# A change to a kernel

A Trainium2 kernel in raw Bass. Each change is traced through the code before it is run; then its result is given, and at the end why.

## The inputs

From the reference program:

~~~python
kernel_name = 'mk_adj_ffn_d1_adj_r2_523c96'
~~~

The reference program's inputs, by name, type and shape:

~~~text
x: float32 [4096, 512]
adj: float32 [4096, 4096]
L0_gnn_key: float32 [4096, 512]
L0_gnn_value: float32 [4096, 512]
L0_gnn_Wq: float32 [512, 512]
L0_gnn_bq: float32 [512]
L0_gnn_Wk: float32 [512, 512]
L0_gnn_bk: float32 [512]
L0_gnn_Wv: float32 [512, 512]
L0_gnn_bv: float32 [512]
L0_gnn_Wm: float32 [512, 512]
L0_gnn_bm: float32 [512]
L0_ffn_Wg: float32 [512, 8]
L0_ffn_bg: float32 [8]
L0_ffn_We: float32 [8, 512, 512]
L0_ffn_be: float32 [8, 512]
~~~

## The kernel

This version passes the check below. Parts that the changes do not touch are left out, as marked.

~~~python
from contextlib import ExitStack
import concourse.bass as bass
from concourse import mybir
F32 = mybir.dt.float32
F16 = mybir.dt.float16
U32 = mybir.dt.uint32
ALU = mybir.AluOpType
ACT = mybir.ActivationFunctionType
AX_X = mybir.AxisListType.X
P = 128
NEG = -1e9
THRESHOLD = 1e-5
EPS = 1e-5
WS = 16.0
def graph_attention_moe_kernel(nc, x, adj, keyT, valueT, Wq, bq, Wk, bk, Wv, bv, WmT, bm, Wg, bg, WeT, be, outs):
    N, D = x.shape
    E = WeT.shape[0]
    KC = D // P
    T = N // P
# ... lines 20 to 23 left out
    C = N // CW
    MT = CW // P
    HALVES = len(outs)
    TH = T // HALVES
    NH = N // HALVES
    REGION = TH + 1
    DUMMY = E * REGION
# ... lines 31 to 38 stand in the diff
    BEHIND = 4
    ADJ, PTR, SB, LAG = 4, 4, 4, 2
# ... lines 41 to 49 stand in the diff
    WORK = 17922
    ctx = ExitStack()
    with ctx:
        def sb(name, shape, dt):
            return ctx.enter_context(nc.sbuf_tensor(name, shape, dt))
        def sem(name):
            return ctx.enter_context(nc.semaphore(name))
        key_region = sb("key_region", [P, 2 * KC * N], F16)
        val_region = sb("val_region", [P, 2 * T * D], F16)
# ... lines 59 to 65 stand in the diff
        def carve(words):
            at = taken[0]
            taken[0] += words
            assert taken[0] <= WORK, taken
            return work[:, at:at + words]
        foldA = carve(KC * D).bitcast(F16).rearrange("p (h k d) -> p h k d", h=2, k=KC)
# ... lines 72 to 92 left out
        row_hi_part, row_lo_part = row_split[:, 0:D], row_split[:, D:2 * D]
        ynT = carve(KC * P).bitcast(F16).rearrange("p (f n) -> p f n", f=2 * KC)
        x_res = carve(D)
        x1_out = carve(D)
        row_buf = carve(ROW)
# ... lines 98 to 117 stand in the diff
        c_row = sb("c_row", [P, D], F32)
        bq_col = sb("bq_col", [P, KC], F32)
# ... lines 120 to 139 left out
        inv_sum = sb("inv_sum", [P, 1], F32)
# ... lines 141 to 174 left out
        tok_gates = sb("tok_gates", [P, TURN], F32)
        tok_id = lambda b: tok_ids[:, b:b + 1]
        tok_gate = lambda b: tok_gates[:, b:b + 1]
        ps = ctx.enter_context(nc.psum_tensor("ps", [P, 8, 512], F32))
        tr_bank = lambda i: ps[:, i % 4, :]
# ... lines 180 to 185 stand in the diff
        y_bank = lambda b: ps[:, b, :]
        tokT_bank = lambda b: ps[:, 5 + 2 * b, :]
        q_dram = nc.dram_tensor("q_scratch", (T, P, 2 * KC * P), F16, kind="Internal").ap()
        slots = [nc.dram_tensor(f"slots{h}", ((DUMMY + 1) * P, ROW), F32, kind="Internal").ap() for h in range(HALVES)]
        x_tiles = x.rearrange("(t p) d -> t p d", p=P)
        x_groups = x.rearrange("(t p) d -> p t d", p=P)
        keyT_v = keyT.rearrange("(k p) n -> p k n", p=P)
# ... lines 193 to 199 stand in the diff
        consts_ready = sem("consts_ready")
        ident_step = sem("ident_step")
# ... lines 202 to 235 left out
        s_mm = sem("s_mm")
        s_read = sem("s_read")
# ... lines 238 to 243 left out
        p_hi = sem("p_hi")
        p_lo = sem("p_lo")
        pT_loaded = [sem(f"pT_loaded{b}") for b in range(PTR)]
        pv_mm = sem("pv_mm")
        sum_done = sem("sum_done")
        sum_ws_done = sem("sum_ws_done")
        inv_done = sem("inv_done")
# ... lines 251 to 260 stand in the diff
        yvar_done = sem("yvar_done")
# ... lines 262 to 276 left out
        slotted = sem("slotted")
        tables_step = sem("tables_step")
# ... lines 279 to 285 stand in the diff
        tokT_lo = sem("tokT_lo")
        y_mm = sem("y_mm")
# ... lines 288 to 301 stand in the diff
                return self.turn * (TURN // n) + ((self.first - back) // n + 1)
            def added(self, back):
# ... lines 304 to 324 stand in the diff
            for o in range(KC):
                for dst, src in ((wq_raw, Wq), (wk_raw, Wk)):
                    sp.dma_start(dst[:, o, :], src[o * P:(o + 1) * P, :]).then_inc(wqk_loaded[o], 16)
            with nc.allow_non_contiguous_dma(reason="small bias columns"):
# ... lines 329 to 331 left out
                sp.dma_start(bg_all[:, :], bg.rearrange("(a e) -> a e", a=1).to_broadcast([P, E])).then_inc(b_loaded, 16)
# ... lines 333 to 335 left out
            def load_group(g):
                sp.dma_start(val_in, valueT_v[:, :, bass.ds(g * GW, GW)]).then_inc(val_loaded, 16)
                sp.dma_start(x_in, x_groups[:, bass.ds(g * GT, GT), :]).then_inc(x_loaded, 16)
# ... lines 339 to 363 left out
            def settle():
                sp.sem_inc(wait_passed_sp, 1)
            def residual_io(t, h):
                sp.wait_ge(x1_done, t + 1)
                settle()
                sp.dma_start(x_res, x_tiles[t + 1]).then_inc(xres_loaded, 16)
                sp.dma_start(out_tiles[h][t - h * TH], x1_out).then_inc(x1_stored, 16)
            def adjacency(t, c):
                sp.wait_ge(s_read, t * C + c - ADJ + 1)
                settle()
                sp.dma_start(adj_in[:, c % ADJ, :], adj_tiles[t, :, c * CW:(c + 1) * CW]).then_inc(adj_loaded[c % ADJ], 16)
            def turn_probs(t, c):
                sp.wait_ge(p_lo, t * C + c + 1)
                settle()
                if not (is0(t) and c < PTR):
                    sp.wait_ge(pv_mm, t * C + c - PTR + 1)
                settle()
                sp.dma_start_transpose(pT[:, c % PTR, :, :], p_split[:, c, :]).then_inc(pT_loaded[c % PTR], 16)
            def turn_rows(t):
# ... lines 383 to 389 stand in the diff
                adjacency(t, 5)
# ... lines 391 to 396 stand in the diff
                for c in range(ADJ, C):
                    turn_probs(t - 1, c)
                    if not last:
# ... lines 400 to 412 stand in the diff
            for c in range(ADJ, C):
# ... lines 414 to 417 left out
            with sp.Fori(2, TH + 2) as t:
                attend_io(t, 0)
            attend_io(TH + 2, 1)
            pad_regions(0)
# ... lines 422 to 473 stand in the diff
        def _(pool):
            nc.gpsimd.memset(ident[:, :], 0.0).then_inc(ident_step, 1)
            pool.wait_ge(ident_step, 1)
            nc.gpsimd.affine_select(out=ident[:, :], in_=ident[:, :], compare_op=ALU.not_equal, fill=1.0, base=0,
                                    pattern=[[-1, P]], channel_multiplier=1).then_inc(consts_ready, 1)
            for e in range(E):
                last = nc.gpsimd.memset(iota_e[:, e:e + 1], float(e))
            last.then_inc(consts_ready, 1)
# ... lines 482 to 503 left out
            def settle():
                pool.sem_inc(wait_passed_pool, 1)
# ... lines 506 to 509 left out
            def scatter_row(t, h, i):
                if i:
                    pool.wait_ge(slotted, t * 32 + 16)
                else:
                    pool.wait_ge(slot_step, t * SLOT_STEPS + SLOT_STEPS)
                settle()
                nc.gpsimd.tensor_copy(row_gate, gate[:, i:i + 1]).then_inc(gate_put, 1)
                pool.wait_ge(gate_put, t * 2 + i + 1)
                settle()
                nc.gpsimd.indirect_dma_start(
                    out=slots[h], out_offset=bass.IndirectOffsetOnAxis(ap=slots_u[:, i:i + 1], axis=0),
                    in_=row_buf, in_offset=None).then_inc(slotted, 16)
# ... lines 522 to 533 left out
            def add_block(st):
                pool.wait_ge(y_scaled, st.count())
                settle()
                if st.has(1):
                    first = pool.value_load(tab_first[0:1, bass.ds(st.at, 1)], min_val=0, max_val=16)
                if st.has(BEHIND):
                    pool.wait_ge(y_added[(st.first - BEHIND) % RING], st.added(BEHIND))
                    settle()
                for back in range(1, BEHIND):
                    if st.has(back):
# ... lines 544 to 570 stand in the diff
                act.wait_ge(fold_mm, i + 1)
                dst = (foldA if i < KC else foldV)[:, 0, i % KC, :]
                nc.scalar.activation(dst, ps[:, i, :], ACT.Copy, scale=WS).then_inc(fold_hi, 1)
            def split_values(g):
# ... lines 575 to 577 left out
                nc.scalar.activation(vT[:, 0], val_in, ACT.Copy).then_inc(val_hi, 1)
# ... lines 579 to 612 left out
            def exponent(t, c):
# ... lines 614 to 620 left out
                if not is0(t):
                    act.wait_ge(pT_loaded[c % PTR], (t - 1) * 16 * (C // PTR) + 16 * (c // PTR + 1))
                nc.scalar.activation(p_split[:, c, 0:CW], w[:, c * CW:(c + 1) * CW], ACT.Exp,
                                     bias=exp_bias[:, :], scale=1.0 / SS).then_inc(p_hi, 1)
# ... lines 625 to 631 stand in the diff
                exponent(t - 1, 4)
                absolute(t, 1)
                for c in range(5, C):
# ... lines 635 to 644 stand in the diff
            def split_rows(t):
                act.wait_ge(yn_done, t + 1)
                if not is0(t):
                    act.wait_ge(ynT_loaded, t * 16)
                nc.scalar.activation(row_hi_part, yn, ACT.Copy).then_inc(row_hi, 1)
            def gap_exponent(t):
# ... lines 651 to 675 stand in the diff
                    act.wait_ge(y_mm, st.count(YB))
                nc.scalar.activation(tokT[:, st.bank, 0], tokT_bank(st.b2).rearrange("p (k n) -> p k n", k=KC),
                                     ACT.Copy).then_inc(tokT_hi, 1)
            def block_gate(st):
                act.wait_ge(y_biased, st.count())
# ... lines 681 to 707 stand in the diff
            def settle():
                dve.sem_inc(wait_passed, 1)
# ... lines 710 to 712 left out
            for i, col in ((0, bk_col), (1, bv_col)):
                for k in range(KC):
                    last = nc.vector.tensor_scalar(x_wide[i][:, k, :], ones[:, :], col[:, k:k + 1], None, ALU.mult)
            last.then_inc(bias_cols_wide, 1)
            nc.vector.tensor_scalar(wg_split[:, :, 0:E], wg[:, :, :], WS, None, ALU.mult).then_inc(wg_hi, 1)
# ... lines 718 to 738 left out
            def spread(g):
                dve.wait_ge(x_loaded, g * 16 + 16)
                for s in range(GT):
                    last = nc.vector.bn_stats(stats[:, s, :], x_in[:, s, :])
# ... lines 743 to 745 left out
                for s in range(GT):
                    last = nc.vector.bn_aggr(moments[:, s, :], stats[:, s, :])
# ... lines 748 to 824 left out
            def low_half(t, c):
                dve.wait_ge(p_hi, t * C + c + 1)
                nc.vector.tensor_tensor(p_split[:, c, CW:2 * CW], prob[:, c % 2, :], p_split[:, c, 0:CW],
                                        ALU.subtract).then_inc(p_lo, 1)
            def inverse_sum(t):
# ... lines 830 to 832 left out
                nc.vector.tensor_scalar(row_sum_ws[:, :], row_sum[:, :], WS, None, ALU.mult).then_inc(sum_ws_done, 1)
                dve.wait_ge(sum_ws_done, t + 1)
                nc.vector.reciprocal(inv_sum[:, :], row_sum_ws[:, :]).then_inc(inv_done, 1)
                dve.wait_ge(xres_loaded, t * 16 + 16)
                nc.vector.tensor_tensor(x_res, x_res, c_row[:, :], ALU.add).then_inc(xc_done, 1)
            def residual(t):
                dve.wait_ge(xc_done, t + 1)
                dve.wait_ge(inv_done, t + 1)
# ... lines 841 to 847 stand in the diff
                times_adj(0, c)
# ... lines 849 to 851 left out
            def route_stats(t):
                dve.wait_ge(x1_done, t + 1)
                nc.vector.bn_stats(stats[:, 0, :], x1_out).then_inc(ystats_done, 1)
# ... lines 855 to 900 left out
            def route_slots(t):
# ... lines 902 to 904 left out
                for i in range(2):
                    step(nc.vector.tensor_tensor_reduce(out=slot_junk[:, :], in0=pick[:, i, :], in1=slot_of[:, :],
                                                        scale=1.0, scalar=0.0, op0=ALU.mult, op1=ALU.add,
# ... lines 908 to 910 left out
            def tables(h):
# ... lines 912 to 945 left out
                nc.vector.tensor_scalar(tab_first[:, of_half], run_start[:, :], 16.0, None, ALU.mult)
                nc.vector.tensor_scalar(tab_expert[:, of_half], tab_f[:, 1, :], float(E - 1), None, ALU.min
                                        ).then_inc(tables_done, 1)
            def first_slots(h):
                if h:
# ... lines 951 to 957 stand in the diff
                times_adj(t, 0)
                low_half(t - 1, 3)
                mask(t, 0)
                times_adj(t, 1)
                low_half(t - 1, 4)
                mask(t, 1)
                low_half(t - 1, 5)
                low_half(t - 1, 6)
                times_adj(t, 2)
                low_half(t - 1, 7)
                mask(t, 2)
                if h is not None:
# ... lines 970 to 975 stand in the diff
                times_adj(t, 4)
                inverse_sum(t - 1)
# ... lines 978 to 990 stand in the diff
                if h is not None:
                    route_slots(t - 2)
            attend(1)
            dve.wait_ge(pads_ready, 5)
            nc.vector.tensor_copy(tri_half[:, :], tri[:, :]).then_inc(halves_ready, 1)
# ... lines 996 to 1039 stand in the diff
            def block_bias(st):
                e = dve.value_load(tab_expert[0:1, bass.ds(st.at, 1)], min_val=0, max_val=E - 1)
                dve.wait_ge(y_mm, st.count())
                if st.has(2):
# ... lines 1044 to 1078 stand in the diff
            def product(bank, pairs):
                n = len(pairs)
                for k, (st, mv) in enumerate(pairs):
                    nc.tensor.matmul(bank, st[0], mv[0], start=(k == 0), stop=False)
                    nc.tensor.matmul(bank, st[0], mv[1], start=False, stop=False)
                    last = nc.tensor.matmul(bank, st[1], mv[0], start=False, stop=(k == n - 1))
                return last
            def exact(bank, pairs):
                n = len(pairs)
                for k, (st, mv) in enumerate(pairs):
                    last = nc.tensor.matmul(bank, st, mv, start=(k == 0), stop=(k == n - 1))
                return last
            for o in range(KC):
                pe.wait_ge(wqk_loaded[o], 32)
                for i in range(KC):
                    last = nc.tensor.matmul(ps[:, i, :], wq_raw[:, o, i * P:(i + 1) * P], wk_raw[:, o, :],
# ... lines 1095 to 1114 left out
            def project(g):
                def turn(s):
# ... lines 1117 to 1121 left out
                    for k in range(KC):
                        last = nc.tensor.transpose(tr_bank(s)[:, k * P:(k + 1) * P],
# ... lines 1124 to 1146 left out
            def scores(t, c):
                q = q_in
                if is0(t):
                    pe.wait_ge(key_lo, c + 1)
                if isinstance(t, int) and t == 1:
                    q = q_in1
                    if c == 0:
                        pe.wait_ge(q1_loaded, 16)
                elif c == 0:
                    pe.wait_ge(q_loaded, 16 if is0(t) else t * 16)
                if not (is0(t) and c < SB):
                    pe.wait_ge(s_read, t * C + c - SB + 1)
                product(s_bank(c), [((q[:, 0, k, :], q[:, 1, k, :]),
                                     (kT[:, 0, k, c * CW:(c + 1) * CW], kT[:, 1, k, c * CW:(c + 1) * CW]))
# ... lines 1161 to 1175 stand in the diff
                if not is0(t):
                    pe.wait_ge(slot_step, t * SLOT_STEPS)
                for f in range(2 * KC):
                    last = nc.tensor.matmul(gate_bank, ynT[:, f, :], wg_split[:, f % KC, :],
                                            start=(f == 0), stop=(f == 2 * KC - 1))
                last.then_inc(gate_mm, 1)
            def ranks(t):
                pe.wait_ge(pick_step, t * PICK_STEPS + PICK_STEPS)
                nc.tensor.matmul(rank_bank, tri_half[:, :], picked[:, :], start=True, stop=True)
                nc.tensor.matmul(count_bank, ones_half[:, :], picked[:, :], start=True, stop=True).then_inc(rank_mm, 1)
            def attend(t, routes):
                scores(t, 0)
                scores(t, 1)
                for c in range(C):
                    if c >= LAG:
                        times_values(t - 1, c - LAG)
                    elif routes:
                        times_values(t - 2, C + c - LAG)
                    if c == 6 and routes:
                        ranks(t - 2)
                    if c + 2 < C:
                        scores(t, c + 2)
                    if c == 4 and routes:
                        gate_logits(t - 2)
            for c in range(C):
                scores(0, c)
            pe.wait_ge(proj_lo, G * 8)
# ... lines 1203 to 1255 stand in the diff
    import numpy as np
# ... lines 1257 to 1278 left out
~~~

## The check

Each version is built for the chip and then run in the instruction-level simulator with its race detector on. The run must end, and the outputs must be finite and agree with the reference within bounds. A version can fail by a data race, a semaphore race, a deadlock, NaN or inf, wrong values, a read of memory that it has not written, or a refusal by the build. The simulator fills memory that was never written with NaN and refuses most reads of bytes that still belong to an earlier tile.

## Change 1, to the kernel above

~~~diff
--- before.py
+++ after.py
@@ -31,8 +31,9 @@
     BLOCKS = (2 * NH + E * (P - 1)) // P
     SEQ = HALVES * BLOCKS
     TURN = 16
-    EARLY = 23
-    LATE = 7
+    LEAD = 15
+    AHEAD = 2
+    TOKS = 16
     ROW = D + 2
     RING = 8
     YB = 4
@@ -41,9 +42,10 @@
     GATE_STEPS, PICK_STEPS, SLOT_STEPS = 9, 2, 5
     TURNS_AFTER = ((), (0, 1), (2, 3), ())
     TABLE_STEPS = 14
-    assert TURN % RING == 0 and (BLOCKS - EARLY) % TURN == 0 and (BLOCKS - LATE) % TURN == 0 and (T % HALVES) == 0
-    SPLIT_EARLY = C
-    assert SPLIT_EARLY == E and 2 * E - SPLIT_EARLY <= EARLY
+    assert TURN % RING == 0 and TURN == TOKS and (SEQ - 2 * LEAD) % TURN == 0 and (T % HALVES) == 0
+    PIECES = 4
+    WP = D // 2
+    assert E * 2 == TH
     PRIMED = 16
     SS = WS * float(N) ** 0.5
     assert D == 512 and GW == 512 and SS == 1024.0
@@ -59,7 +61,7 @@
         work = sb("work", [P, WORK], F32)
         kT = key_region[:, :].rearrange("p (h k n) -> p h k n", h=2, k=KC)
         v = val_region[:, :].rearrange("p (h t d) -> p h t d", h=2, t=T)
-        we = key_region[:, :].rearrange("p (h e k o) -> p h e k o", h=2, e=E, k=KC)
+        we = key_region[:, :].rearrange("p (e h k o) -> p e h k o", h=2, e=E, k=KC)
         raw = val_region[:, 0:8 * KC * D].bitcast(F32).rearrange("p (w k d) -> p w k d", w=4, k=KC)
         wq_raw, wk_raw, wv_raw, wmT_raw = (raw[:, i] for i in range(4))
         taken = [0]
@@ -98,20 +100,19 @@
         yn, row_id, row_gate = row_buf[:, 0:D], row_buf[:, D:D + 1], row_buf[:, D + 1:D + 2]
         q1_words = carve(KC * P)
         q_in1 = q1_words.bitcast(F16).rearrange("p (h k n) -> p h k n", h=2, k=KC)
+        we_stage = q1_words[:, 0:WP]
+        we_halves = q1_words[:, WP:2 * WP].bitcast(F16).rearrange("p (h o) -> p h o", h=2)
         behind = q1_words[0:1, 0:BLOCKS * E].rearrange("p (b e) -> p b e", b=BLOCKS)
         taken[0] = 0
         be_all = carve(E * D).rearrange("p (e d) -> p e d", e=E)
-        we_odd = carve(KC * D).rearrange("p (k o) -> p k o", k=KC)
         tokT = carve(YB * KC * P).bitcast(F16).rearrange("p (b h k n) -> p b h k n", b=YB, h=2, k=KC)
-        we_even = carve(KC * D).rearrange("p (k o) -> p k o", k=KC)
-        we_in = (we_even, we_odd)
         y_tmp = carve(2 * D).rearrange("p (b d) -> p b d", b=2)
         assert taken[0] <= 12288
         moe_words = val_region[:, :].bitcast(F32)
         y_out = moe_words[:, 0:RING * D].rearrange("p (b d) -> p b d", b=RING)
         tok_in = [work[:, at:at + ROW] for at in range(12288, 12288 + YB * ROW, ROW)]
-        tok_in += [moe_words[:, at:at + ROW] for at in range(RING * D, RING * D + (RING - YB) * ROW, ROW)]
-        assert len(tok_in) == RING and 12288 + YB * ROW <= 14848
+        tok_in += [moe_words[:, at:at + ROW] for at in range(RING * D, RING * D + (TOKS - YB) * ROW, ROW)]
+        assert len(tok_in) == TOKS and 12288 + YB * ROW <= 14848
         ident = sb("ident", [P, P], F32)
         ones = sb("ones", [P, P], F32)
         neg_half = sb("neg_half", [P, GT], F32)
@@ -180,6 +181,7 @@
         mm_bank = lambda i: ps[:, 4 + i % 4, :]
         s_bank = lambda c: ps[:, c % SB, :]
         o_bank = ps[:, 4, :]
+        o_last = ps[:, 3, :]
         gate_bank = ps[:, 6, 0:2 * E]
         rank_bank = ps[:, 6, 32:32 + E]
         count_bank = ps[:, 6, 48:48 + E]
@@ -193,7 +195,8 @@
         valueT_v = valueT.rearrange("(k p) n -> p k n", p=P)
         adj_tiles = adj.rearrange("(t p) n -> t p n", p=P)
         out_tiles = [o.rearrange("(t p) d -> t p d", p=P) for o in outs]
-        weT_v = WeT.rearrange("e (k p) o -> e p k o", p=P)
+        weT_parts = WeT.rearrange("e (a k p) (c o) -> (e a) p k c o", a=2, p=P, c=2)
+        we_dram = nc.dram_tensor("we_halves", (2 * E, P, 2, 2 * D), F16, kind="Internal").ap()
         wqk_loaded = [sem(f"wqk_loaded{o}") for o in range(KC)]
         wvm_loaded = sem("wvm_loaded")
         b_loaded = sem("b_loaded")
@@ -251,10 +254,12 @@
         xc_done = sem("xc_done")
         x1_done = sem("x1_done")
         x1_stored = sem("x1_stored")
-        we_loaded = [sem(f"we_loaded{b}") for b in range(2)]
-        we_hi = sem("we_hi")
-        we_lo = sem("we_lo")
-        be_loaded = sem("be_loaded")
+        piece_loaded = sem("piece_loaded")
+        piece_hi = sem("piece_hi")
+        piece_lo = sem("piece_lo")
+        piece_stored = sem("piece_stored")
+        we_loaded = [sem(f"we_loaded{e}") for e in range(E)]
+        we_ready = sem("we_ready")
         pads_ready = sem("pads_ready")
         ystats_done = sem("ystats_done")
         ymom_done = sem("ymom_done")
@@ -279,7 +284,7 @@
         slots_reset = sem("slots_reset")
         tables_done = sem("tables_done")
         padded = [sem(f"padded{h}") for h in range(HALVES)]
-        tok_loaded = [sem(f"tok_loaded{b}") for b in range(RING)]
+        tok_loaded = [sem(f"tok_loaded{b}") for b in range(TOKS)]
         tok_meta = sem("tok_meta")
         tokT_mm = sem("tokT_mm")
         tokT_hi = sem("tokT_hi")
@@ -288,14 +293,20 @@
         y_biased = sem("y_biased")
         y_scaled = sem("y_scaled")
         y_added = [sem(f"y_added{b}") for b in range(RING)]
-        halves_of_k = (slice(0, KC // 2), slice(KC // 2, KC))
         is0 = lambda g: isinstance(g, int) and g == 0
         isl = lambda g, n: isinstance(g, int) and g == n - 1
         class Step:
-            def __init__(self, first, turn, h):
-                self.first, self.turn, self.h = first, turn, h
-                self.at = first + turn * TURN if not is0(turn) else first
-                self.b2, self.bank, self.b8, self.meta = first % 2, first % YB, first % RING, first % TURN
+            def __init__(self, first, turn=0):
+                self.first, self.turn = first, turn
+                middle = LEAD <= first < SEQ - LEAD
+                self.h = (first - LEAD) % 2 if middle else int(first >= LEAD)
+                if middle:
+                    k = (first - LEAD) // 2 + (0 if self.h else LEAD)
+                else:
+                    k = first if first < LEAD else first - BLOCKS
+                at = k + self.h * BLOCKS
+                self.at = at if is0(turn) else at + turn * (TURN // 2)
+                self.b2, self.bank, self.b8, self.b16 = first % 2, first % YB, first % RING, first % TOKS
             def count(self, back=0):
                 return self.turn * TURN + (self.first - back + 1)
             def uses(self, n, back=0):
@@ -304,21 +315,15 @@
                 return self.uses(RING, back) * 16 + PRIMED
             def has(self, back):
                 return self.first >= back
-        def early_steps():
-            return [Step(s, 0, 0) for s in range(EARLY)]
-        def late_steps():
-            return [Step(BLOCKS + s, 0, 1) for s in range(LATE)]
-        def turn_steps(j, h):
-            return [Step((EARLY, BLOCKS + LATE)[h] + i, j, h) for i in range(TURN)]
-        TURNS = ((BLOCKS - EARLY) // TURN, (BLOCKS - LATE) // TURN)
-        AHEAD = 2
-        MIDDLE = (SEQ - EARLY) // TURN
-        def middle_steps(j):
-            return [Step(EARLY + i, j, None) for i in range(TURN)]
-        def end_steps():
-            return [Step(s, 0, None) for s in range(EARLY + MIDDLE * TURN, SEQ)]
-        def ahead(st):
-            return Step(st.first + AHEAD, st.turn, None)
+            def ahead(self):
+                return Step(self.first + AHEAD, self.turn)
+        def lead_steps():
+            return [Step(s) for s in range(LEAD)]
+        def turn_steps(j):
+            return [Step(LEAD + i, j) for i in range(TURN)]
+        def tail_steps():
+            return [Step(s) for s in range(SEQ - LEAD, SEQ)]
+        TURNS = (SEQ - 2 * LEAD) // TURN
         block = ctx.enter_context(nc.Block())
         @block.sync
         def _(sp):
@@ -383,7 +388,19 @@
                 sp.wait_ge(row_lo, t + 1)
                 settle()
                 sp.dma_start_transpose(ynT, row_split).then_inc(ynT_loaded, 16)
+            def split_piece(i, q):
+                if not (is0(i) and q == 0):
+                    sp.wait_ge(piece_lo, i * PIECES + q)
+                settle()
+                sp.dma_start(we_stage, weT_parts[i, :, q // 2, q % 2, :]).then_inc(piece_loaded, 16)
+            def store_piece(i, q):
+                sp.wait_ge(piece_lo, i * PIECES + q + 1)
+                settle()
+                sp.dma_start(we_dram[i, :, :, q * WP:(q + 1) * WP], we_halves).then_inc(piece_stored, 16)
             def attend_io(t, h=None, last=False):
+                splits = h == 0
+                if splits:
+                    split_piece(t - 2, 0)
                 turn_probs(t - 1, 0)
                 turn_probs(t - 1, 1)
                 adjacency(t, 4)
@@ -391,6 +408,9 @@
                 turn_probs(t - 1, 2)
                 adjacency(t, 6)
                 turn_probs(t - 1, 3)
+                if splits:
+                    store_piece(t - 2, 0)
+                    split_piece(t - 2, 1)
                 if h is not None:
                     residual_io(t - 2, h)
                 adjacency(t, 7)
@@ -400,13 +420,16 @@
                         adjacency(t + 1, c - ADJ)
                     if c == 4 and h is not None:
                         turn_rows(t - 2)
+                    if splits and c in (5, 6, 7):
+                        store_piece(t - 2, c - 4)
+                        if c < 7:
+                            split_piece(t - 2, c - 3)
                 if not last:
                     sp.wait_ge(s_mm, t * C + C)
                     settle()
                     sp.dma_start(q_in, q_dram[t + 1]).then_inc(q_loaded, 16)
             def pad_regions(h):
                 sp.wait_ge(tables_done, h + 1)
-                sp.wait_ge(slotted, 32 * TH * (h + 1))
                 for e in range(E):
                     at = sp.value_load(pad_at[0:1, h, e:e + 1], min_val=0, max_val=(DUMMY - 1) * P)
                     sp.dma_start(slots[h][bass.ds(at, P), :], pad_row[:, :]).then_inc(padded[h], 16)
@@ -422,52 +445,57 @@
             with sp.Fori(TH + 3, T - 1) as t:
                 attend_io(t, 1)
             attend_io(T - 1, 1, last=True)
-            sp.wait_ge(s_read, T * C)
-            sp.dma_start(we_in[0], weT_v[0]).then_inc(we_loaded[0], 16)
-            for c in range(4):
+            for c in range(5):
                 turn_probs(T - 1, c)
-            for b in range(PTR):
-                sp.wait_ge(pT_loaded[b], 16 * (2 * T - 1))
-            sp.dma_start(we_in[1], weT_v[1]).then_inc(we_loaded[1], 16)
-            residual_io(T - 2, 1)
-            turn_probs(T - 1, 4)
+                if c == 3:
+                    residual_io(T - 2, 1)
             turn_rows(T - 2)
-            sp.wait_ge(p_hi, T * C)
-            sp.dma_start(be_all, be.rearrange("(a e) d -> a e d", a=1).to_broadcast([P, E, D])).then_inc(be_loaded, 16)
-            turn_probs(T - 1, 5)
-            turn_probs(T - 1, 6)
-            turn_probs(T - 1, 7)
+            for c in range(5, C):
+                turn_probs(T - 1, c)
             def load_block(st):
-                if st.has(RING):
-                    sp.wait_ge(tokT_mm, st.count(RING))
-                    sp.wait_ge(tok_meta, st.count(RING))
+                if st.has(TOKS):
+                    sp.wait_ge(tokT_mm, st.count(TOKS))
+                    sp.wait_ge(tok_meta, st.count(TOKS))
                 at = sp.value_load(tab_row[0:1, bass.ds(st.at, 1)], min_val=0, max_val=DUMMY * P)
-                sp.dma_start(tok_in[st.b8], slots[st.h][bass.ds(at, P), :]).then_inc(tok_loaded[st.b8], 16)
+                sp.dma_start(tok_in[st.b16], slots[st.h][bass.ds(at, P), :]).then_inc(tok_loaded[st.b16], 16)
+            def expert_ready(e):
+                sp.wait_ge(we_loaded[e], 48)
+                sp.sem_inc(we_ready, 1)
+            lead = lead_steps()
             sp.wait_ge(padded[0], 16 * E)
             for b in range(RING):
                 sp.wait_ge(y_added[b], PRIMED)
+            sp.wait_ge(slotted, 32 * TH)
             sp.wait_ge(bias_done, T)
             sp.wait_ge(s_mm, T * C)
             sp.wait_ge(p_lo, T * C)
             sp.wait_ge(tables_done, 1)
-            for i, st in enumerate(early_steps()):
-                if i == YB:
-                    sp.wait_ge(pv_mm, T * C)
-                    sp.wait_ge(x1_done, T)
-                    sp.dma_start(out_tiles[1][TH - 1], x1_out).then_inc(x1_stored, 16)
-                if i == 6:
-                    turn_rows(T - 1)
+            for st in lead[:YB]:
                 load_block(st)
+            expert_ready(0)
+            sp.wait_ge(pv_mm, T * C)
+            load_block(lead[4])
+            load_block(lead[5])
+            sp.wait_ge(x1_done, T)
+            sp.dma_start(out_tiles[1][TH - 1], x1_out).then_inc(x1_stored, 16)
+            expert_ready(1)
+            turn_rows(T - 1)
+            for st in lead[6:]:
+                load_block(st)
+            expert_ready(2)
             pad_regions(1)
-            with sp.Fori(0, TURNS[0]) as j:
-                for st in turn_steps(j, 0):
+            expert_ready(3)
+            sp.wait_ge(slotted, 32 * T)
+            sp.wait_ge(padded[1], 16 * E)
+            for st in turn_steps(0):
+                load_block(st)
+                if st.first < LEAD + E - 4:
+                    expert_ready(st.first - LEAD + 4)
+            with sp.Fori(1, TURNS) as j:
+                for st in turn_steps(j):
                     load_block(st)
-            sp.wait_ge(padded[1], 16 * E)
-            for st in late_steps():
+            for st in tail_steps():
                 load_block(st)
-            with sp.Fori(0, TURNS[1]) as j:
-                for st in turn_steps(j, 1):
-                    load_block(st)
             for b in range(RING):
                 sp.wait_ge(y_added[b], 16 * len(range(b, SEQ, RING)) + PRIMED)
         @block.gpsimd
@@ -544,27 +572,24 @@
                         pool.wait_ge(y_added[(st.first - back) % RING], first + (st.added(back) - 16))
                         settle()
                 nc.gpsimd.indirect_dma_start(
-                    out=outs[st.h], out_offset=bass.IndirectOffsetOnAxis(ap=tok_id(st.meta), axis=0),
+                    out=outs[st.h], out_offset=bass.IndirectOffsetOnAxis(ap=tok_id(st.b16), axis=0),
                     in_=y_out[:, st.b8, :], in_offset=None, compute_op=ALU.add).then_inc(y_added[st.b8], 16)
             for b in range(RING):
                 pool.wait_ge(y_added[b], PRIMED)
                 settle()
             pool.wait_ge(x1_stored, 16 * TH)
             pool.wait_ge(tables_done, 1)
-            for i, st in enumerate(early_steps()):
+            for st in lead_steps():
                 add_block(st)
-                if i in (10, 13):
-                    scatter_row(T - 1, 1, int(i == 13))
-            with pool.Fori(0, TURNS[0]) as j:
-                for st in turn_steps(j, 0):
-                    add_block(st)
+                if st.first in (6, 8):
+                    scatter_row(T - 1, 1, int(st.first == 8))
             pool.wait_ge(x1_stored, 16 * T)
             pool.wait_ge(tables_done, 2)
-            for st in late_steps():
+            with pool.Fori(0, TURNS) as j:
+                for st in turn_steps(j):
+                    add_block(st)
+            for st in tail_steps():
                 add_block(st)
-            with pool.Fori(0, TURNS[1]) as j:
-                for st in turn_steps(j, 1):
-                    add_block(st)
         @block.scalar
         def _(act):
             for i in range(2 * KC):
@@ -625,7 +650,12 @@
             for c in range(C):
                 absolute(0, c)
             act.wait_ge(q_stored, G * 16)
-            def attend(t, routes):
+            def piece_high(i, q):
+                act.wait_ge(piece_loaded, i * (PIECES * 16) + (q + 1) * 16)
+                if not (is0(i) and q == 0):
+                    act.wait_ge(piece_stored, i * (PIECES * 16) + q * 16)
+                nc.scalar.activation(we_halves[:, 0, :], we_stage, ACT.Copy, scale=WS).then_inc(piece_hi, 1)
+            def attend(t, routes, splits=False):
                 for c in range(4):
                     exponent(t - 1, c)
                 absolute(t, 0)
@@ -635,10 +665,14 @@
                     exponent(t - 1, c)
                 for c in range(2, 4):
                     absolute(t, c)
+                    if splits:
+                        piece_high(t - 2, c - 2)
                 if routes:
                     split_rows(t - 2)
                 for c in range(4, 7):
                     absolute(t, c)
+                    if splits and c > 4:
+                        piece_high(t - 2, c - 3)
                 if routes:
                     gap_exponent(t - 2)
                 absolute(t, 7)
@@ -651,25 +685,33 @@
                 act.wait_ge(gate_step, t * GATE_STEPS + 6)
                 nc.scalar.activation(egap[:, :], gap[:, :], ACT.Exp).then_inc(egap_done, 1)
             attend(1, False)
-            with act.Fori(2, T) as t:
+            with act.Fori(2, TH + 2) as t:
+                attend(t, True, True)
+            with act.Fori(TH + 2, T) as t:
                 attend(t, True)
-            def expert_hi(n):
-                e, ks = n // 2, halves_of_k[n % 2]
-                if n % 2 == 0 and 0 < e < E - 1:
-                    act.wait_ge(we_lo, n)
-                    nc.scalar.dma_start(we_in[(e + 1) % 2], weT_v[e + 1]).then_inc(we_loaded[(e + 1) % 2], 16)
-                act.wait_ge(we_loaded[e % 2], 16 * (e // 2 + 1))
-                nc.scalar.activation(we[:, 0, e, ks], we_in[e % 2][:, ks], ACT.Copy, scale=WS).then_inc(we_hi, 1)
+            def load_expert(e):
+                for a in range(2):
+                    nc.scalar.dma_start(we[:, e, :, 2 * a:2 * a + 2, :].rearrange("p h k o -> p h (k o)"),
+                                        we_dram[2 * e + a]).then_inc(we_loaded[e], 16)
+            def load_bias(e):
+                nc.scalar.dma_start(be_all[:, e, :], be[e:e + 1, :].to_broadcast([P, D])).then_inc(we_loaded[e], 16)
+            act.wait_ge(piece_stored, 16 * PIECES * 2 * E)
+            act.wait_ge(s_mm, T * C)
+            load_expert(0)
+            load_expert(1)
             for c in range(C):
                 exponent(T - 1, c)
-                if c >= 4:
-                    expert_hi(c - 4)
+                if c == 3:
+                    load_expert(2)
                 if c == 6:
                     split_rows(T - 2)
-            for c in range(4, C):
-                expert_hi(c)
-                if c == 5:
-                    gap_exponent(T - 2)
+            act.wait_ge(p_hi, T * C)
+            for e in range(3):
+                load_bias(e)
+            for e in range(3, E):
+                load_expert(e)
+                load_bias(e)
+            gap_exponent(T - 2)
             def block_hi(st):
                 act.wait_ge(tokT_mm, st.count())
                 if st.has(YB):
@@ -681,27 +723,26 @@
                 if st.has(RING):
                     act.wait_ge(y_added[st.b8], st.added(RING))
                 nc.scalar.activation(y_out[:, st.b8, :], y_tmp[:, st.b2, :], ACT.Copy,
-                                     scale=tok_gate(st.meta)).then_inc(y_scaled, 1)
+                                     scale=tok_gate(st.b16)).then_inc(y_scaled, 1)
             for b in range(PTR):
                 act.wait_ge(pT_loaded[b], 16 * 2 * T)
-            for st in early_steps()[:AHEAD]:
+            lead = lead_steps()
+            for st in lead[:AHEAD]:
                 block_hi(st)
-            for i, st in enumerate(early_steps()):
-                if SPLIT_EARLY + i < 2 * E:
-                    expert_hi(SPLIT_EARLY + i)
-                block_hi(ahead(st))
+            for st in lead:
+                block_hi(st.ahead())
                 block_gate(st)
-                if i == 0:
+                if st.first == 0:
                     split_rows(T - 1)
-                if i == 6:
+                if st.first == 4:
                     gap_exponent(T - 1)
-            with act.Fori(0, MIDDLE) as j:
-                for st in middle_steps(j):
-                    block_hi(ahead(st))
+            with act.Fori(0, TURNS) as j:
+                for st in turn_steps(j):
+                    block_hi(st.ahead())
                     block_gate(st)
-            for st in end_steps():
+            for st in tail_steps():
                 if st.first + AHEAD < SEQ:
-                    block_hi(ahead(st))
+                    block_hi(st.ahead())
                 block_gate(st)
         @block.vector
         def _(dve):
@@ -841,7 +882,7 @@
                 dve.wait_ge(pv_mm, t * C + C)
                 if not is0(t):
                     dve.wait_ge(x1_stored, t * 16)
-                nc.vector.scalar_tensor_tensor(x1_out, o_bank, inv_sum[:, :], x_res, ALU.mult,
+                nc.vector.scalar_tensor_tensor(x1_out, o_last if isl(t, T) else o_bank, inv_sum[:, :], x_res, ALU.mult,
                                                ALU.add).then_inc(x1_done, 1)
             row_consts(0)
             for c in range(C):
@@ -951,7 +992,12 @@
                     dve.wait_ge(tables_done, h)
                 nc.vector.tensor_copy(next_slot[:, :], region_start[:, :]).then_inc(slots_reset, 1)
                 dve.wait_ge(slots_reset, h + 1)
+            def piece_low(i, q):
+                dve.wait_ge(piece_hi, i * PIECES + q + 1)
+                nc.vector.scalar_tensor_tensor(we_halves[:, 1, :], we_stage, WS, we_halves[:, 0, :],
+                                               ALU.mult, ALU.subtract).then_inc(piece_lo, 1)
             def attend(t, h=None):
+                splits = h == 0
                 for c in range(3):
                     low_half(t - 1, c)
                 row_consts(t)
@@ -970,6 +1016,8 @@
                     residual(t - 2)
                     route_stats(t - 2)
                 times_adj(t, 3)
+                if splits:
+                    piece_low(t - 2, 0)
                 mask(t, 3)
                 if h is not None:
                     route_rows(t - 2)
@@ -978,13 +1026,19 @@
                 if h is not None:
                     route_low(t - 2, h)
                 mask(t, 4)
+                if splits:
+                    piece_low(t - 2, 1)
                 times_adj(t, 5)
                 mask(t, 5)
+                if splits:
+                    piece_low(t - 2, 2)
                 times_adj(t, 6)
                 mask(t, 6)
                 if h is not None:
                     route_top2(t - 2)
                     route_gates(t - 2)
+                if splits:
+                    piece_low(t - 2, 3)
                 times_adj(t, 7)
                 mask(t, 7)
                 softmax_bias(t)
@@ -996,44 +1050,30 @@
             first_slots(0)
             with dve.Fori(2, TH + 2) as t:
                 attend(t, 0)
+            dve.wait_ge(piece_stored, 16 * PIECES * 2 * E)
             tables(0)
             first_slots(1)
             with dve.Fori(TH + 2, T) as t:
                 attend(t, 1)
-            def expert_lo(n):
-                e, ks = n // 2, halves_of_k[n % 2]
-                dve.wait_ge(we_hi, n + 1)
-                nc.vector.scalar_tensor_tensor(we[:, 1, e, ks].rearrange("p k o -> p (k o)"),
-                                               we_in[e % 2][:, ks].rearrange("p k o -> p (k o)"), WS,
-                                               we[:, 0, e, ks].rearrange("p k o -> p (k o)"),
-                                               ALU.mult, ALU.subtract).then_inc(we_lo, 1)
             for c in range(5):
                 low_half(T - 1, c)
             residual(T - 2)
             route_stats(T - 2)
             low_half(T - 1, 5)
-            expert_lo(0)
             route_rows(T - 2)
             low_half(T - 1, 6)
-            expert_lo(1)
             route_low(T - 2, 1)
             low_half(T - 1, 7)
-            expert_lo(2)
             inverse_sum(T - 1)
-            expert_lo(3)
-            expert_lo(4)
             route_top2(T - 2)
-            expert_lo(5)
             route_gates(T - 2)
-            expert_lo(6)
             route_slots(T - 2)
-            expert_lo(7)
             def block_lo(st):
-                dve.wait_ge(tok_loaded[st.b8], st.uses(RING) * 16)
+                dve.wait_ge(tok_loaded[st.b16], st.uses(TOKS) * 16)
                 if st.has(TURN):
                     dve.wait_ge(y_added[st.b8], st.added(TURN))
-                nc.vector.tensor_copy(tok_id(st.meta), tok_in[st.b8][:, D:D + 1])
-                nc.vector.tensor_copy(tok_gate(st.meta), tok_in[st.b8][:, D + 1:D + 2]).then_inc(tok_meta, 1)
+                nc.vector.tensor_copy(tok_id(st.b16), tok_in[st.b16][:, D:D + 1])
+                nc.vector.tensor_copy(tok_gate(st.b16), tok_in[st.b16][:, D + 1:D + 2]).then_inc(tok_meta, 1)
                 dve.wait_ge(tokT_hi, st.count())
                 nc.vector.tensor_tensor(tokT[:, st.bank, 1], tokT_bank(st.b2).rearrange("p (k n) -> p k n", k=KC),
                                         tokT[:, st.bank, 0], ALU.subtract).then_inc(tokT_lo, 1)
@@ -1044,35 +1084,33 @@
                     dve.wait_ge(y_scaled, st.count(2))
                 nc.vector.scalar_tensor_tensor(y_tmp[:, st.b2, :], y_bank(st.bank), 1.0 / WS, be_all[:, e, :],
                                                ALU.mult, ALU.add).then_inc(y_biased, 1)
-            for st in early_steps()[:AHEAD]:
+            lead = lead_steps()
+            for st in lead[:AHEAD]:
                 block_lo(st)
             residual(T - 1)
             route_stats(T - 1)
-            dve.wait_ge(be_loaded, 16)
             dve.wait_ge(tables_done, 1)
-            for i, st in enumerate(early_steps()):
-                if SPLIT_EARLY + i < 2 * E:
-                    expert_lo(SPLIT_EARLY + i)
-                block_lo(ahead(st))
-                if i == 0:
+            for st in lead:
+                block_lo(st.ahead())
+                if st.first == 0:
                     route_rows(T - 1)
                 block_bias(st)
-                if i == 0:
+                if st.first == 0:
                     route_low(T - 1, 1)
-                if i == 6:
+                if st.first == 4:
                     route_top2(T - 1)
                     route_gates(T - 1)
-                if i == 9:
+                if st.first == 7:
                     route_slots(T - 1)
                     tables(1)
             dve.wait_ge(tables_done, 2)
-            with dve.Fori(0, MIDDLE) as j:
-                for st in middle_steps(j):
-                    block_lo(ahead(st))
+            with dve.Fori(0, TURNS) as j:
+                for st in turn_steps(j):
+                    block_lo(st.ahead())
                     block_bias(st)
-            for st in end_steps():
+            for st in tail_steps():
                 if st.first + AHEAD < SEQ:
-                    block_lo(ahead(st))
+                    block_lo(st.ahead())
                 block_bias(st)
         @block.tensor
         def _(pe):
@@ -1161,15 +1199,18 @@
                                     for k in range(KC)]).then_inc(s_mm, 1)
             def times_values(t, c):
                 pe.wait_ge(pT_loaded[c % PTR], t * 16 * (C // PTR) + 16 * (c // PTR + 1))
-                if c == 0 and not is0(t):
+                if c == 0 and isl(t, T):
+                    pe.wait_ge(s_read, T * C)
+                elif c == 0 and not is0(t):
                     pe.wait_ge(x1_done, t)
+                bank = o_last if isl(t, T) else o_bank
                 for m in range(MT):
                     st = (pT[:, c % PTR, m, :], pT[:, c % PTR, MT + m, :])
                     mv = (v[:, 0, c * MT + m, :], v[:, 1, c * MT + m, :])
                     first, final = c == 0 and m == 0, c == C - 1 and m == MT - 1
-                    nc.tensor.matmul(o_bank, st[0], mv[0], start=first, stop=False)
-                    nc.tensor.matmul(o_bank, st[0], mv[1], start=False, stop=False)
-                    last = nc.tensor.matmul(o_bank, st[1], mv[0], start=False, stop=final)
+                    nc.tensor.matmul(bank, st[0], mv[0], start=first, stop=False)
+                    nc.tensor.matmul(bank, st[0], mv[1], start=False, stop=False)
+                    last = nc.tensor.matmul(bank, st[1], mv[0], start=False, stop=final)
                 last.then_inc(pv_mm, 1)
             def gate_logits(t):
                 pe.wait_ge(ynT_loaded, t * 16 + 16)
@@ -1203,53 +1244,70 @@
             attend(1, False)
             pe.wait_ge(wg_lo, 1)
             pe.wait_ge(halves_ready, 1)
-            with pe.Fori(2, T) as t:
+            with pe.Fori(2, T - 1) as t:
                 attend(t, True)
+            def attend_last():
+                t = T - 1
+                scores(t, 0)
+                scores(t, 1)
+                for c in range(C - LAG, C):
+                    times_values(t - 2, c)
+                for c in range(2, 6):
+                    scores(t, c)
+                times_values(t - 1, 0)
+                scores(t, 6)
+                times_values(t - 1, 1)
+                gate_logits(t - 2)
+                scores(t, 7)
+                for c in range(2, C):
+                    times_values(t - 1, c)
+                    if c == 4:
+                        ranks(t - 2)
+            attend_last()
             def turn_block(st):
-                pe.wait_ge(tok_loaded[st.b8], st.uses(RING) * 16)
+                pe.wait_ge(tok_loaded[st.b16], st.uses(TOKS) * 16)
                 if st.has(2):
                     pe.wait_ge(tokT_lo, st.count(2))
                 for k in range(KC):
                     last = nc.tensor.transpose(tokT_bank(st.b2)[:, k * P:(k + 1) * P],
-                                               tok_in[st.b8][:, k * P:(k + 1) * P], ident[:, :])
+                                               tok_in[st.b16][:, k * P:(k + 1) * P], ident[:, :])
                 last.then_inc(tokT_mm, 1)
-            def multiply_block(st, early):
+            def multiply_block(st, waits):
                 e = pe.value_load(tab_expert[0:1, bass.ds(st.at, 1)], min_val=0, max_val=E - 1)
-                if early:
-                    pe.wait_ge(we_lo, e * 2 + 2)
+                if waits:
+                    pe.wait_ge(we_ready, e + 1)
                 pe.wait_ge(tokT_lo, st.count())
                 if st.has(YB):
                     pe.wait_ge(y_biased, st.count(YB))
                 product(y_bank(st.bank), [((tokT[:, st.bank, 0, k, :], tokT[:, st.bank, 1, k, :]),
-                                         (we[:, 0, e, k, :], we[:, 1, e, k, :])) for k in range(KC)]).then_inc(y_mm, 1)
-            for c in range(C - LAG, C):
-                times_values(T - 2, c)
-            pe.wait_ge(s_read, T * C)
+                                         (we[:, e, 0, k, :], we[:, e, 1, k, :])) for k in range(KC)]).then_inc(y_mm, 1)
+            lead = lead_steps()
             for c in range(C):
                 times_values(T - 1, c)
                 if c == 4:
                     gate_logits(T - 2)
                 if c == 6:
                     ranks(T - 2)
-                    for st in early_steps()[:AHEAD]:
+                    for st in lead[:AHEAD]:
                         turn_block(st)
             pe.wait_ge(tables_done, 1)
-            for i, st in enumerate(early_steps()):
-                turn_block(ahead(st))
+            for st in lead:
+                turn_block(st.ahead())
+                if st.first == 3:
+                    pe.wait_ge(x1_done, T)
                 multiply_block(st, True)
-                if i == 5:
+                if st.first == 3:
                     gate_logits(T - 1)
-                if i == 8:
+                if st.first == 6:
                     ranks(T - 1)
-            pe.wait_ge(we_lo, 2 * E)
             pe.wait_ge(tables_done, 2)
-            with pe.Fori(0, MIDDLE) as j:
-                for st in middle_steps(j):
-                    turn_block(ahead(st))
-                    multiply_block(st, False)
-            for st in end_steps():
+            with pe.Fori(0, TURNS) as j:
+                for st in turn_steps(j):
+                    turn_block(st.ahead())
+                    multiply_block(st, True)
+            for st in tail_steps():
                 if st.first + AHEAD < SEQ:
-                    turn_block(ahead(st))
+                    turn_block(st.ahead())
                 multiply_block(st, False)
 def kernel(x, adj, L0_gnn_key, L0_gnn_value, L0_gnn_Wq, L0_gnn_bq, L0_gnn_Wk, L0_gnn_bk, L0_gnn_Wv, L0_gnn_bv,
            L0_gnn_Wm, L0_gnn_bm, L0_ffn_Wg, L0_ffn_bg, L0_ffn_We, L0_ffn_be):
~~~

### Trace

1. Hunks in order.
- Constants: EARLY/LATE become LEAD=15, AHEAD=2, TOKS=16; PIECES=4, WP=D//2.
- `we` layout becomes expert-major; `we_stage`/`we_halves` are placed on `q1_words`; `we_in` is dropped and `tokT`, `y_tmp` move.
- `tok_in` grows from 8 to 16 slots, `tok_loaded` to 16 semaphores.
- PSUM: `o_last` = bank 3 for tile T-1.
- DRAM scratch `we_dram`; semaphores `piece_*`, `we_loaded[e]`, `we_ready`.
- `Step` interleaves the two halves; lead, turn and tail lists replace the old ones.
- sync: pieces split in `attend_io`, the `slotted` wait leaves `pad_regions`, new `load_block` and `expert_ready` sequence.
- gpsimd, scalar, vector, tensor: matching loops, `piece_high`, `piece_low`, `load_expert`, `load_bias`, `attend_last`.

2. Numbers. SS = 16·sqrt(N) = 1024 gives N=4096, T=32, TH=16, NH=2048. `assert E * 2 == TH` gives E=8. The old assert SPLIT_EARLY == E with SPLIT_EARLY = C gives C=8, so CW=512 and MT=4. BLOCKS = (4096+1016)//128 = 39, SEQ=78, and (78-30)%16 = 0, so TURNS=3. The asserts hold.

3. Does `Step` visit every block once? Lead 0..14 is half 0, k 0..14. Middle: step 15 is h=0, k=15; step 16 is h=1, k=0; step 62 is h=1, k=23; half 0 ends at k=38. Tail 63..77 gives k=24..38 of half 1. Each turn adds 8 to `at`, which matches 16 interleaved steps. `ahead()` in the final turn yields Step(31,2) and Step(32,2) with a wrong `at`, but `block_hi`, `block_lo` and `turn_block` use only banks, b16 and counts. That is harmless.

4. Piece pipeline: can `we_stage` overwrite `q_in1` still being read? `attend_io(1)` ends with `sp.wait_ge(s_mm, t * C + C)`, if its call in the omitted lines is the ordinary one. At i=0, q=0 load, ACT high, DVE low and store follow in a chain. `piece_high` waits for `piece_stored` of q-1, and `split_piece` waits for `piece_lo` of q-1, so one load and one store are in flight at a time. `behind` shares these words; DVE waits `piece_stored` = 16·4·16 = 1024 before `tables(0)`.

5. Could that chain deadlock in a middle tile? ACT's `piece_high(1)` follows `absolute(t,3)`; it needs store 0, which needs `piece_low(0)` after `times_adj(t,3)`, and `absolute(t,3)` comes before it. Sync's c=5 adjacency waits s_read t·8+6, satisfiable before `piece_high(2)`. Store 1 follows, then load 2, then `absolute(t,6)`. No cycle appears in the printed lines.

6. Bank 3. `times_values(T-1, 0)` waits `s_read` T·C, so all scores are out. `y_bank(3)` is the same bank; the tensor queue waits `x1_done` T before `multiply_block` of step 3, after the residual read. Closed by that line.

7. Experts. `load_expert` waits the full `piece_stored` and `s_mm` T·C before overwriting the key region. Each `we_loaded[e]` receives two weight DMAs and one bias DMA, 48 in all, which is the value `expert_ready` awaits; `multiply_block` waits `we_ready` e+1. The Trainium skill's DMA page says only the full count means the data landed; 48 is the full count.

8. Pads without `slotted`: sync waits `slotted` 32·TH before lead loads and 32·T before the middle, together with `padded`. The loads see both kinds of row. Pad rows follow each region's used rows, though `pad_at` is computed in omitted lines.

9. Token slots. `load_block` guards reuse only under `if st.has(TOKS)`, and `has` is `self.first >= back`, decided at build time from `first`, ignoring `turn`. Lead steps 0..14 fill slots 0..14 with no wait. `turn_steps(0)` covers first 15..30: step 15 is the first use of slot 15, correctly unguarded; step 16 waits `tokT_mm` 1 and step 30 waits 15.

10. Now `sp.Fori(1, TURNS)` at j=1. The same list starts at first=15, so `has(16)` is false and no wait is emitted. This is real step 31, b16 = 15, the second write of `tok_in[15]`. The required values would be `tokT_mm` and `tok_meta` ≥ st.count(16) = 16+0 = 16. Does anything earlier on sync supply them? The preceding load, step 30, waited for only 15, meaning steps 0..14. `expert_ready` and `padded` say nothing of step 15's transpose. So nothing closes this. At j=2 real step 47 repeats it against step 31.

11. What is live then? Tensor runs `turn_block` for step 15 only after `multiply_block` of step 12, one whole block of matmuls after step 14's transpose. Sync passes the step 30 wait when step 14 is transposed and its metadata read, then issues step 31 at once after a table read. That DMA writes `tok_in[15]` while tensor has still to transpose it and DVE to copy id and gate from it. Sync has also not observed `tok_loaded[15]`'s first 16, so the two DMA writes themselves are unordered; the DMA page states that one queue does not order two DMAs' writes.

12. Same test on `block_lo`: its steps come from `ahead()`, first 17..32 in turns, so `has(TURN)` is always true there and the `y_added` wait stands. `block_hi` with YB and `block_gate` with RING use thresholds 4 and 8, below 15. Only `load_block` is caught. The tail starts at 63 and is guarded.

13. Weighing. The missing wait at step 31 is in the build on every schedule, and the timing in step 11 makes the overwrite likely. The same load also puts a second increment on `tok_loaded[15]` beside the consumers' ≥16 waits, but the unordered write to the slot is the primary fault; wrong rows would be its consequence. Nothing traced earlier fails. The forecast is a data race on `tok_in[15]`.

Verdict before the run: it fails with a data race (chance of passing: 5 in 100).

### Result

The version failed with a data race.

~~~text
RaceCondition: Single-core race (core 0)
WRITE(val_region) without proper synchronization with prior op READ(val_region) which is DVE instruction #2818, but this WRITE is only synchronized with DVE instructions through #2815. The current op is SDMA packets on HWDGE queue of SP (qSPDynamicHW) engines 0,1,2,3,4,5,6,7,8,9,10,11,12,13,14,15 (#863 on engine 0).
Prior Instruction I-6135 : DVE TensorCopy wait:S[tok_loaded15]>=16 out=[dt.uint32@tok_ids_set+15:[[16, 128], [1, 1]]] in=[dt.float32@val_region_set+10262:[[16384, 128], [1, 1]]] 
Current Instruction I-1565 :  SP DMACopy out=[dt.float32@val_region_set+9750:[[16384, 128], [1, 514]], R64[SP_bcreg0_lo:SP_bcreg0_hi]] in=[dt.float32@slots0_set:R[SP_tmp_1563][[514, 128], [1, 514]], R64[SP_bcreg0_lo:SP_bcreg0_hi]] queue=qSPDynamicHW mode=Copy oob_is_err=True cce_op=AluOpType.bypass single_packet=False ant_dge_precooked=True  update:S[tok_loaded15]+=16
~~~

## Trying a fix

Step 10 names it: at j=1, `first` 15 skips `if st.has(TOKS)`. I-1565 writes slot 15, words 9750 to 10263; I-6135 reads id word 10262 = 9750 + 512, as DVE #2818, beyond #2815. The loop's first load needs both waits, at `turn * 16`.

~~~diff
--- before.py
+++ after.py
@@ -454,5 +454,5 @@
                 turn_probs(T - 1, c)
             def load_block(st):
-                if st.has(TOKS):
+                if st.has(TOKS) or not is0(st.turn):
                     sp.wait_ge(tokT_mm, st.count(TOKS))
                     sp.wait_ge(tok_meta, st.count(TOKS))
~~~

At j=1 the load of slot 15 now waits for counts of 16 and at j=2 for 32, so the transpose and both metadata copies precede each overwrite. Step 15 is consumed by `ahead()` in the lead, without needing step 31, so no cycle arises. Other printed `has` guards hold in the turns. The remaining risk is a later fault in turns 1 and 2 or the tail, which the first run did not finish. Chance of passing: 83 in 100.

The patched version passed the check.

The run confirms that waiting for `tokT_mm` and `tok_meta` on the load of step 31, and likewise of step 47, removes the race, and that no later fault shows in the turns or the tail; the patched version was not run on a chip. It cures the fault: `is0(st.turn)` keeps step 15's first use unguarded, so no needless order is added. The change keeps its 16 slots and its interleaved halves.

## Why change 1 failed

The rule that decides it is the message's, with the code supplying the count: a DMA's write needs a wait covering another engine's earlier read of the same bytes. Before the change the ring was 8 deep and the loops began at 23 and at BLOCKS + 7, so `st.has(RING)` held for every step in them. A chip is exposed too: the failing version holds no wait there, and the Trainium skill's architecture page ("The Big Picture") says that the engines run in parallel and synchronize only through semaphores. Actual corruption is not run.

The trace in hindsight. The verdict was right, by the true cause. Step 10 decided it, and holds; its repeat at step 47 also holds, since step 46 waits for 31 and step 47 needs 32. One false step: step 7, "`multiply_block` waits `we_ready` e+1": the tail calls `multiply_block(st, False)`, which emits no such wait. Steps 4, 5 and 8 rested partly on left-out lines. Step 12's "Only `load_block` is caught" survives the other `has` tests. Step 13's second increment of `tok_loaded[15]` beside waits for 16 is harmless in the patched version: the new waits place it after both consumers have passed theirs.

To carry over. When a ring's depth or a loop's starting step changes, test every reuse guard decided at build time on the loop body's first step for later trips, because in a body whose first index is below the ring depth, the steps below that depth have no wait on any trip, unless the guard also tests the turn.
